# A change to a kernel

A Trainium2 kernel in Tile. Each change is traced through the code before it is run; then its result is given, and at the end why.

## The inputs

From the reference program:

~~~python
kernel_name = 'mk_recurrent_d1_jaxref_r4_bd9711'
_drawn_inputs = setup_inputs
def setup_inputs(seed: int=0):
    np.random.seed(seed)
    _w = jnp.asarray
    def _L0_attn_setup():
        import jax, jax.numpy as jnp
        import numpy as np
        BH = 32
        BW = 32
        key = jax.random.key(seed)
        k1, k2, k3, k4 = jax.random.split(key, 4)
        B, S, K, N = (2, 512, 1024, 1024)
        data = jax.random.normal(k1, (B, S, K), dtype=jnp.float32)
        weight = jax.random.normal(k2, (N, K), dtype=jnp.float32) * 0.02
        bias = jax.random.normal(k3, (N,), dtype=jnp.float32) * 0.02
        Nb, Kb = (N // BH, K // BW)
        block_on = jax.random.uniform(k4, (Nb, Kb)) < 0.3
        mask = jnp.repeat(jnp.repeat(block_on, BH, axis=0), BW, axis=1).astype(jnp.int32)
        return {'data': data, 'mask': mask, 'weight': weight, 'bias': bias}
    _L0_attn_in = _L0_attn_setup()
    def _L0_ffn_setup():
        import jax, jax.numpy as jnp
        import numpy as np
        import math
        B, S, IN, OUT = (4, 512, 1024, 1024)
        E, R, K = (8, 64, 128)
        SCALE = 64.0 / 64.0
        MULTIPLIER = 1.0
        key = jax.random.key(seed)
        ks = jax.random.split(key, 6)
        return {'x': jax.random.normal(ks[0], (B, S, IN), jnp.float32), 'W_org': jax.random.normal(ks[1], (OUT, IN), jnp.float32) * 0.02, 'lora_down': jax.random.normal(ks[2], (E, IN, R), jnp.float32) * 0.02, 'lora_up': jax.random.normal(ks[3], (E, R, OUT), jnp.float32) * 0.02, 'lora_keys': jax.random.normal(ks[4], (E, K), jnp.float32), 'Wq': jax.random.normal(ks[5], (K, IN), jnp.float32) * 0.02}
    _L0_ffn_in = _L0_ffn_setup()
    _d = {'L0_attn_data': _L0_attn_in['data'], 'L0_attn_mask': _L0_attn_in['mask'], 'L0_attn_weight': _L0_attn_in['weight'], 'L0_attn_bias': _L0_attn_in['bias'], 'L0_ffn_W_org': _L0_ffn_in['W_org'], 'L0_ffn_lora_down': _L0_ffn_in['lora_down'], 'L0_ffn_lora_up': _L0_ffn_in['lora_up'], 'L0_ffn_lora_keys': _L0_ffn_in['lora_keys'], 'L0_ffn_Wq': _L0_ffn_in['Wq']}
    _x0 = _d['L0_attn_data']
    _d['L0_attn_data'] = jax.random.normal(jax.random.fold_in(jax.random.key(seed), 1), (2, 1024, 1024), dtype=_x0.dtype)
    del _x0
    return _d
def setup_inputs(seed=0):
    import zlib
    import numpy as np
    out = dict(_drawn_inputs(seed))
    spreads = {}
    factors = {'L0_attn_bias': 8.0,
     'L0_ffn_lora_down': 8.0,
     'L0_ffn_lora_up': 8.0,
     'L0_ffn_lora_keys': 8.0,
     'L0_ffn_Wq': 8.0}
    for name, (base, spread) in spreads.items():
        noise = np.random.default_rng([zlib.crc32(name.encode()), seed]).standard_normal(out[name].shape)
        drawn = base * np.exp(spread * noise) if base else spread * noise
        out[name] = jnp.asarray(drawn.astype(out[name].dtype))
    for name, factor in factors.items():
        out[name] = (out[name] * factor).astype(out[name].dtype)
    return out
~~~

## The kernel

This version passes the check below. Lines that stand in the diff are not repeated here, as marked.

~~~python
import math
from contextlib import ExitStack
import concourse.bass as bass
import concourse.tile as tile
from concourse import mybir
from concourse._compat import with_exitstack
from concourse.masks import make_identity
F32 = mybir.dt.float32
F32R = mybir.dt.float32r
BF16 = mybir.dt.bfloat16
I32 = mybir.dt.int32
AF = mybir.ActivationFunctionType
ALU = mybir.AluOpType
AX = mybir.AxisListType
P = 128
B = 2
S = 1024
D = 1024
NKT = D // P
NH = 512
NQ = 256
# ... lines 22 to 27 stand in the diff
    tc: tile.TileContext,
    x: bass.AP,
    xT: bass.AP,
    mask: bass.AP,
    wT: bass.AP,
    bias: bass.AP,
    worgT: bass.AP,
    down: bass.AP,
    up: bass.AP,
    keysT: bass.AP,
    wqT: bass.AP,
    out: bass.AP,
):
    nc = tc.nc
    cpool = ctx.enter_context(tc.tile_pool(name="const", bufs=1))
    wpool = ctx.enter_context(tc.tile_pool(name="wslot", bufs=2))
    xpool = ctx.enter_context(tc.tile_pool(name="xg", bufs=2))
    cupool = ctx.enter_context(tc.tile_pool(name="cu", bufs=1))
    stash_p = ctx.enter_context(tc.tile_pool(name="stash", bufs=8))
    nat = ctx.enter_context(tc.tile_pool(name="nat", bufs=3))
    stage = ctx.enter_context(tc.tile_pool(name="stage", bufs=2))
    small = ctx.enter_context(tc.tile_pool(name="small", bufs=2))
    ps_acc = ctx.enter_context(tc.tile_pool(name="ps_acc", bufs=4, space=bass.MemoryType.PSUM))
    ps_w = ctx.enter_context(tc.tile_pool(name="ps_w", bufs=2, space=bass.MemoryType.PSUM))
    ps_s = ctx.enter_context(tc.tile_pool(name="ps_s", bufs=2, space=bass.MemoryType.PSUM))
    ident = cpool.tile([P, P], F32, name="ident")
    make_identity(nc, ident)
    ones_r = cpool.tile([P, P], F32R, name="ones_r")
    nc.vector.memset(ones_r.bitcast(F32), 1.0)
    inv_s = cpool.tile([P, 1], F32, name="inv_s")
    nc.vector.memset(inv_s, 1.0 / S)
    mhalf = cpool.tile([P, 1], F32, name="mhalf")
    nc.vector.memset(mhalf, -0.5)
    ebase = cpool.tile([P, E_], F32, name="ebase")
    nc.vector.memset(ebase, math.e)
    expand = cpool.tile([P, NKT * P], BF16, name="expand")
    nc.vector.memset(expand, 1.0)
    ex4 = expand.rearrange("p (kb i) -> p kb i", i=32)
    nc.gpsimd.affine_select(
        out=ex4, in_=ex4, compare_op=ALU.is_ge, fill=0.0, base=0,
        pattern=[[-4, 32], [0, 32]], channel_multiplier=1,
    )
    nc.gpsimd.affine_select(
        out=ex4, in_=ex4, compare_op=ALU.is_ge, fill=0.0, base=3,
        pattern=[[4, 32], [0, 32]], channel_multiplier=-1,
    )
    pick4 = cpool.tile([P, 4], F32, name="pick4")
    nc.vector.tensor_reduce(pick4, ident.rearrange("p (a j) -> p j a", j=4), AX.X, ALU.add)
    keys_sb = cpool.tile([P, E_], F32, name="keys_sb")
    bias_bc = cpool.tile([P, D], F32, name="bias_bc")
    wq_sb = cpool.tile([P, NKT, P], F32, name="wq_sb")
    m_sb = cpool.tile([P, NKT, 32], F32, name="m_sb")
    rstd = cpool.tile([P, B * TPB], F32, name="rstd")
# ... lines 81 to 193 stand in the diff
                mp[:, kt, :], lhsT=expand[:, kt * P : (kt + 1) * P],
# ... lines 195 to 200 stand in the diff
        st = stage.tile([P, NH], F32, name="ws", tag="st", bufs=6)
        nc.sync.dma_start(st, wT[kt * P : (kt + 1) * P, h * NH : (h + 1) * NH])
        nc.vector.tensor_tensor(
            st.rearrange("p (b i) -> p b i", i=32),
            st.rearrange("p (b i) -> p b i", i=32),
            m_sb[:, kt, 16 * h : 16 * (h + 1)].unsqueeze(2).to_broadcast([P, 16, 32]),
            ALU.mult,
        )
# ... lines 209 to 271 stand in the diff
        for c in range(4):
            st = stage.tile([P, NH], F32, name="us", tag="st", bufs=6)
            nc.sync.dma_start(st, up[c * P : (c + 1) * P, h * NH : (h + 1) * NH])
            s = csel[b][:, c : c + 1]
            hi = t[:, c, 0, :]
            nc.scalar.activation(hi, st, AF.Copy, scale=s)
            nc.vector.scalar_tensor_tensor(
# ... lines 279 to 314 stand in the diff
            nc.vector.tensor_tensor(o, ps, bias_bc[:, c0 : c0 + n], ALU.add)
        else:
            t = b * TPB + i
            nc.vector.scalar_tensor_tensor(
                o, ps, rstd[:, t : t + 1], bias_bc[:, c0 : c0 + n], ALU.mult, ALU.add
            )
# ... lines 321 to 425 stand in the diff
    a = {k: np.asarray(v) for k, v in inputs.items()}
    x = a["L0_attn_data"].reshape(B * S, D)
    mask = a["L0_attn_mask"].reshape(8, 4, 32, 32, 32).transpose(0, 3, 1, 2, 4).reshape(8, P, D)
    down = (
        a["L0_ffn_lora_down"].transpose(0, 2, 1).reshape(4, P, NKT, P).transpose(2, 1, 0, 3)
    )
    return {
        "x": x,
        "xT": x.T,
        "mask": mask,
        "wT": a["L0_attn_weight"].T,
        "bias": a["L0_attn_bias"],
        "worgT": a["L0_ffn_W_org"].T,
        "down": down,
        "up": a["L0_ffn_lora_up"].reshape(E_ * R_, D),
        "keysT": a["L0_ffn_lora_keys"].T,
        "wqT": a["L0_ffn_Wq"].T,
    }
def kernel(**inputs):
    import numpy as np
    import concourse.bacc as bacc
    from concourse.bass_utils import run_bass_kernel_spmd
    nc = bacc.Bacc("TRN2", target_bir_lowering=False, num_devices=1, dynamic_dma_scratch_size=SCRATCH)
    arrays, args = {}, []
    laid = _layout(inputs)
    for name in _ORDER:
        v = np.ascontiguousarray(laid[name])
        arrays[f"in_{name}_dram"] = v
        args.append(
            nc.dram_tensor(f"in_{name}_dram", v.shape, mybir.dt.from_np(v.dtype), kind="ExternalInput").ap()
        )
    args.append(nc.dram_tensor("out_0_dram", (B * S, D), F32, kind="ExternalOutput").ap())
    with tile.TileContext(nc, schedule_with_timeline_sim=True) as tc:
        kernel_body(tc, *args)
    r = run_bass_kernel_spmd(nc, [arrays], core_ids=[0])
    return r.results[0]["out_0_dram"].reshape(B, S, D)
SCRATCH = 1024
~~~

## The check

Each version is built for the chip and then run in the instruction-level simulator with its race detector on. The run must end, and the outputs must be finite and agree with the reference within bounds. A version can fail by a data race, a semaphore race, a deadlock, NaN or inf, wrong values, a read of memory that it has not written, or a refusal by the build. The simulator fills memory that was never written with NaN and refuses most reads of bytes that still belong to an earlier tile. Tile gives a tile its slot at its first write; tiles of one tag take their slots in the order in which the code first writes them, while other ready work may be reordered; a deadlock over slots is found when the kernel is built.

## Change 1, to the kernel above

~~~diff
--- before.py
+++ after.py
@@ -22,6 +22,7 @@
 TPB = S // P
 E_, R_, KQ = 8, 64, 128
 EPS = 1e-5
+NWARM = 13
 @with_exitstack
 def kernel_body(
     ctx: ExitStack,
@@ -81,113 +82,90 @@
     acc = [cpool.tile([P, D], F32, name=f"acc{b}", tag="acc") for b in range(B)]
     xg = {}
     negm = {}
-    def stats(t, xn):
-        st = small.tile([P, 2, 6], F32, name="st", bufs=3)
-        for h in range(2):
-            nc.vector.bn_stats(st[:, h, :], xn[:, h * NH : (h + 1) * NH])
+    stat = {}
+    def bn(t, xn, h):
+        if t not in stat:
+            stat[t] = small.tile([P, 2, 6], F32, name="st", bufs=4)
+        nc.vector.bn_stats(stat[t][:, h, :], xn[:, h * NH : (h + 1) * NH])
+    def rstd_of(t):
         mv = small.tile([P, 2], F32, name="mv", bufs=10)
-        nc.vector.bn_aggr(mv, st)
+        nc.vector.bn_aggr(mv, stat[t])
         ve = small.tile([P, 1], F32, name="ve", bufs=3)
-        nc.gpsimd.tensor_scalar(ve, mv[:, 1:2], EPS, None, ALU.add)
-        r = rstd[:, t : t + 1]
-        nc.gpsimd.tensor_tensor(r, ve, mhalf, ALU.pow)
+        nc.vector.tensor_scalar(ve, mv[:, 1:2], EPS, None, ALU.add)
+        nc.gpsimd.tensor_tensor(rstd[:, t : t + 1], ve, mhalf, ALU.pow)
+        negm[t] = mv[:, 0:1]
+    def shift_of(t):
         mr = small.tile([P, 1], F32, name="mr", bufs=3)
-        nc.gpsimd.tensor_scalar(mr, mv[:, 0:1], r, -1.0, ALU.mult, ALU.mult)
-        return mv[:, 0:1], mr
-    def normed(b, i, src, dst):
-        t = b * TPB + i
-        mean, mr = stats(t, src)
-        negm[t] = mean
-        nc.scalar.activation(dst, src, AF.Identity, bias=mr, scale=rstd[:, t : t + 1])
+        nc.vector.tensor_scalar(mr, negm[t], rstd[:, t : t + 1], -1.0, ALU.mult, ALU.mult)
+        stat[t] = mr
+    def norm(t, src, dst):
+        nc.scalar.activation(dst, src, AF.Identity, bias=stat[t], scale=rstd[:, t : t + 1])
     def nat_tile(b, i):
         t = b * TPB + i
         xn = nat.tile([P, D], F32, name="xnat", tag="nat")
         nc.sync.dma_start(xn, x[t * P : (t + 1) * P, :])
+        bn(t, xn, 0)
+        bn(t, xn, 1)
+        rstd_of(t)
+        shift_of(t)
         if i == 0:
-            normed(b, i, xn, acc[b])
+            norm(t, xn, acc[b])
         else:
-            normed(b, i, xn, xn)
+            norm(t, xn, xn)
             nc.vector.tensor_tensor(acc[b], acc[b], xn, ALU.add)
     def group(b, g):
         if (b, g) not in xg:
             xg[(b, g)] = xpool.tile([P, NKT, 2, NH], F32R, name="xgrp", tag="xg")
         return xg[(b, g)]
-    def tok_direct(b, i, xn):
-        t = b * TPB + i
-        for h in range(2):
-            nc.sync.dma_start(xn[:, h * NH : (h + 1) * NH], x[t * P : (t + 1) * P, h * NH : (h + 1) * NH])
-        normed(b, i, xn, xn)
-        g, j = divmod(i, 4)
+    turned = {}
+    def turn(key, src_cols):
+        pool, tag = ((ps_s, "ps_s"), (ps_w, "psw"))[len(turned) % 2]
+        pt = pool.tile([P, 4, P], F32, name="pt", tag=tag)
+        for k in range(4):
+            nc.tensor.transpose(pt[:, k, :], src_cols(k), ident)
+        turned[key] = pt
+    mean_ps = {}
+    def spread_means(b, g):
+        dh = stage.tile([P, 4, P], F32R, name="dh", tag="st", bufs=6)
+        dl = stage.tile([P, 4, P], F32R, name="dl", tag="st", bufs=6)
+        for j in range(4):
+            m = negm[b * TPB + 4 * g + j]
+            nc.vector.tensor_scalar(dh[:, j, :], ident, m, None, ALU.mult)
+            nc.vector.scalar_tensor_tensor(
+                dl[:, j, :], ident, m, dh[:, j, :].bitcast(F32), ALU.mult, ALU.subtract
+            )
+        ps = ps_s.tile([P, NH], F32, name="mean_ps", tag="ps_s")
+        nc.tensor.matmul(ps, lhsT=ones_r, rhs=dh.rearrange("p j t -> p (j t)"), start=True, stop=False)
+        nc.tensor.matmul(ps, lhsT=ones_r, rhs=dl.rearrange("p j t -> p (j t)"), start=False, stop=True)
+        mean_ps[(b, g)] = ps
+    def xprep(b, g, kt):
         dst = group(b, g)
-        cols = slice(j * P, (j + 1) * P)
-        for h in range(2):
-            pool, tag = ((ps_s, "ps_s"), (ps_w, "psw"))[h]
-            pt = pool.tile([P, 4, P], F32, name="pt", tag=tag)
-            for k in range(4):
-                kt = 4 * h + k
-                nc.tensor.transpose(pt[:, k, :], xn[:, kt * P : (kt + 1) * P], ident)
-            hi = dst[:, 4 * h : 4 * h + 4, 0, cols]
-            nc.scalar.copy(hi, pt)
-            nc.vector.tensor_tensor(dst[:, 4 * h : 4 * h + 4, 1, cols], pt, hi.bitcast(F32), ALU.subtract)
-    def turn_group(b, g, xs, sums):
-        dst = group(b, g)
-        for kt in range(NKT):
-            pool, tag = ((ps_s, "ps_s"), (ps_w, "psw"))[kt % 2]
-            pt = pool.tile([P, NH], F32, name="pt", tag=tag)
-            for j in range(4):
-                nc.tensor.transpose(pt[:, j * P : (j + 1) * P], xs[:, j, kt * P : (kt + 1) * P], ident)
-            hi = dst[:, kt, 0, :]
-            nc.scalar.activation(hi, pt, AF.Copy, accum_out=sums[:, kt : kt + 1])
-            nc.vector.tensor_tensor(dst[:, kt, 1, :], pt, hi.bitcast(F32), ALU.subtract)
-    mean_ps = {}
-    def mean_row(b, g):
-        mean_ps[(b, g)] = ps_s.tile([P, NH], F32, name="mean_ps", tag="ps_s")
-    def mean_tile(b, i):
-        t = b * TPB + i
-        g, j = divmod(i, 4)
-        dh = small.tile([P, P], F32R, name="dh")
-        dl = small.tile([P, P], F32R, name="dl")
-        nc.vector.tensor_scalar(dh, ident, negm[t], None, ALU.mult)
+        t0 = b * S + g * NH
+        st = stage.tile([P, NH], F32, name="xt", tag="st", bufs=6)
+        nc.sync.dma_start(st, xT[kt * P : (kt + 1) * P, t0 : t0 + NH])
+        nc.vector.tensor_tensor(st, st, mean_ps[(b, g)], ALU.subtract)
+        hi = dst[:, kt, 0, :]
+        nc.scalar.copy(hi, st)
+        nc.vector.tensor_tensor(dst[:, kt, 1, :], st, hi.bitcast(F32), ALU.subtract)
+    msum = {}
+    spread = {}
+    def mask_sum(qr, c, mt, eng):
+        if c == 0:
+            msum[qr] = small.tile([P, 2], F32, name="s2")
+        o = msum[qr][:, c : c + 1]
+        if eng is nc.scalar:
+            nc.scalar.activation(mt.bitcast(F32), mt, AF.Copy, accum_out=o)
+        else:
+            nc.vector.tensor_reduce(o, mt, AX.X, ALU.add)
+    def mask_spread(qr):
+        r4 = small.tile([P, 2, 4], BF16, name="r4")
         nc.vector.scalar_tensor_tensor(
-            dl, ident, negm[t], dh.bitcast(F32), ALU.mult, ALU.subtract
+            r4, msum[qr].unsqueeze(2).to_broadcast([P, 2, 4]), 0.0,
+            pick4.unsqueeze(1).to_broadcast([P, 2, 4]), ALU.is_gt, ALU.mult,
         )
-        o = mean_ps[(b, g)][:, j * P : (j + 1) * P]
-        nc.tensor.matmul(o, lhsT=ones_r, rhs=dh, start=True, stop=False)
-        nc.tensor.matmul(o, lhsT=ones_r, rhs=dl, start=False, stop=True)
-    def xprep(b, g, off, ntok):
-        dst = group(b, g)
-        nk = NH // ntok
-        t0 = b * S + g * NH + off
-        for k0 in range(0, NKT, nk):
-            st = stage.tile([P, nk, ntok], F32, name="xt", tag="st", bufs=6)
-            nc.sync.dma_start(
-                st,
-                xT[k0 * P : (k0 + nk) * P, t0 : t0 + ntok].rearrange(
-                    "(k p) t -> p k t", p=P
-                ),
-            )
-            mb = mean_ps[(b, g)][:, off : off + ntok].unsqueeze(1).to_broadcast([P, nk, ntok])
-            nc.vector.tensor_tensor(st, st, mb, ALU.subtract)
-            hi = dst[:, k0 : k0 + nk, 0, off : off + ntok]
-            nc.scalar.copy(hi, st)
-            nc.vector.tensor_tensor(
-                dst[:, k0 : k0 + nk, 1, off : off + ntok], st, hi.bitcast(F32), ALU.subtract
-            )
-    def mask_quarter(qr, hold=None):
-        s2 = small.tile([P, 2], F32, name="s2")
-        for c in range(2):
-            mt = hold[:, c, :] if hold is not None else nat.tile([P, D], I32, name="mt", tag="nat")
-            nc.sync.dma_start(mt, mask[2 * qr + c])
-            nc.scalar.activation(mt.bitcast(F32), mt, AF.Copy, accum_out=s2[:, c : c + 1])
-        on = small.tile([P, 2], F32, name="on")
-        nc.vector.tensor_scalar(on, s2, 0.0, None, ALU.is_gt)
-        r4 = small.tile([P, 2, 4], BF16, name="r4")
-        nc.vector.tensor_tensor(
-            r4,
-            on.unsqueeze(2).to_broadcast([P, 2, 4]),
-            pick4.unsqueeze(1).to_broadcast([P, 2, 4]),
-            ALU.mult,
-        )
+        spread[qr] = r4
+    def mask_apply(qr):
+        r4 = spread[qr]
         mp = ps_s.tile([P, NKT, 8], F32, name="mp", tag="ps_s")
         for kt in range(NKT):
             nc.tensor.matmul(
@@ -195,6 +173,13 @@
                 rhs=r4.rearrange("p a b -> p (a b)"), start=True, stop=True,
             )
         nc.vector.tensor_copy(m_sb[:, :, 8 * qr : 8 * (qr + 1)], mp)
+    def mask_part(qr, c):
+        mt = nat.tile([P, D], I32, name="mt", tag="nat")
+        nc.sync.dma_start(mt, mask[2 * qr + c])
+        mask_sum(qr, c, mt, nc.vector)
+        if c == 1:
+            mask_spread(qr)
+            mask_apply(qr)
     def new_slot():
         return wpool.tile([P, NKT, 2, NH], F32R, name="slot", tag="w")
     def s_chunk(dst, h, kt):
@@ -209,63 +194,53 @@
         hi = dst[:, kt, 0, :]
         nc.scalar.copy(hi, st)
         nc.vector.tensor_tensor(dst[:, kt, 1, :], st, hi.bitcast(F32), ALU.subtract)
-    def s_quarter(dst, qr, hold):
-        c0 = qr * NQ
-        cols = slice(c0 % NH, c0 % NH + NQ)
-        for k0 in range(0, NKT, 4):
-            nc.sync.dma_start(
-                hold[:, k0 : k0 + 4, :],
-                wT[k0 * P : (k0 + 4) * P, c0 : c0 + NQ].rearrange("(k p) n -> p k n", p=P),
-            )
-        for k0 in range(0, NKT, 2):
-            st = hold[:, k0 : k0 + 2, :]
-            for kt in range(k0, k0 + 2):
-                v = hold[:, kt, :].rearrange("p (b i) -> p b i", i=32)
-                eng = nc.gpsimd if qr == 1 or kt % 2 else nc.vector
-                eng.tensor_tensor(
-                    v, v, m_sb[:, kt, 8 * qr : 8 * (qr + 1)].unsqueeze(2).to_broadcast([P, 8, 32]), ALU.mult
-                )
-            hi = dst[:, k0 : k0 + 2, 0, cols]
-            nc.scalar.copy(hi, st)
-            nc.vector.tensor_tensor(dst[:, k0 : k0 + 2, 1, cols], st, hi.bitcast(F32), ALU.subtract)
     csel = {}
     def coeffs(b, sums=None):
-        mp = ps_s.tile([P, NKT], F32, name="mxp", tag="ps_s")
-        for kt in range(NKT):
-            nc.tensor.matmul(
-                mp[:, kt : kt + 1], lhsT=acc[b][:, kt * P : (kt + 1) * P], rhs=inv_s, start=True, stop=True
-            )
-        ms = small.tile([P, NKT], F32, name="ms")
-        if sums is None:
-            nc.vector.tensor_copy(ms, mp)
-        else:
-            nc.vector.scalar_tensor_tensor(ms, sums, 1.0 / S, mp, ALU.mult, ALU.add)
-        qp = ps_s.tile([P, 1], F32, name="qp", tag="ps_s")
-        for kt in range(NKT):
-            nc.tensor.matmul(
-                qp, lhsT=wq_sb[:, kt, :], rhs=ms[:, kt : kt + 1], start=kt == 0, stop=kt == NKT - 1
-            )
-        qb = small.tile([P, P], F32, name="qb", bufs=1)
-        nc.vector.tensor_copy(qb, qp.to_broadcast([P, P]))
-        sp = ps_s.tile([P, E_], F32, name="sp", tag="ps_s")
-        nc.tensor.matmul(sp, lhsT=qb, rhs=keys_sb, start=True, stop=True)
-        sc = small.tile([P, E_], F32, name="sc")
-        nc.vector.tensor_scalar(sc, sp, 1.0 / math.sqrt(KQ), None, ALU.mult)
-        mx = small.tile([P, 1], F32, name="mx")
-        nc.vector.tensor_reduce(mx, sc, AX.X, ALU.max)
-        nc.vector.tensor_scalar(sc, sc, mx, None, ALU.subtract)
-        ex = small.tile([P, E_], F32, name="ex")
-        nc.gpsimd.tensor_tensor(ex, ebase, sc, ALU.pow)
-        sm = small.tile([P, 1], F32, name="sm")
-        nc.vector.tensor_reduce(sm, ex, AX.X, ALU.add)
-        rs = small.tile([P, 1], F32, name="rs")
-        nc.vector.reciprocal(rs, sm)
-        nc.vector.tensor_scalar(ex, ex, rs, None, ALU.mult)
-        c = small.tile([P, 4], F32, name="c")
-        e2 = ex.rearrange("p (j two) -> p two j", two=2)
-        nc.vector.tensor_copy(c[0:64, :], e2[0:64, 0, :])
-        nc.vector.tensor_copy(c[64:128, :], e2[64:128, 1, :])
-        csel[b] = c
+        def mean():
+            mp = ps_s.tile([P, NKT], F32, name="mxp", tag="ps_s")
+            for kt in range(NKT):
+                nc.tensor.matmul(
+                    mp[:, kt : kt + 1], lhsT=acc[b][:, kt * P : (kt + 1) * P], rhs=inv_s, start=True, stop=True
+                )
+            ms = small.tile([P, NKT], F32, name="ms")
+            if sums is None:
+                nc.vector.tensor_copy(ms, mp)
+            else:
+                nc.vector.scalar_tensor_tensor(ms, sums, 1.0 / S, mp, ALU.mult, ALU.add)
+            csel[b] = ms
+        def query():
+            qp = ps_s.tile([P, 1], F32, name="qp", tag="ps_s")
+            for kt in range(NKT):
+                nc.tensor.matmul(
+                    qp, lhsT=wq_sb[:, kt, :], rhs=csel[b][:, kt : kt + 1], start=kt == 0, stop=kt == NKT - 1
+                )
+            qb = small.tile([P, P], F32, name="qb", bufs=1)
+            nc.vector.tensor_copy(qb, qp.to_broadcast([P, P]))
+            csel[b] = qb
+        def scores():
+            sp = ps_s.tile([P, E_], F32, name="sp", tag="ps_s")
+            nc.tensor.matmul(sp, lhsT=csel[b], rhs=keys_sb, start=True, stop=True)
+            sc = small.tile([P, E_], F32, name="sc")
+            nc.vector.tensor_scalar(sc, sp, 1.0 / math.sqrt(KQ), None, ALU.mult)
+            mx = small.tile([P, 1], F32, name="mx")
+            nc.vector.tensor_reduce(mx, sc, AX.X, ALU.max)
+            nc.vector.tensor_scalar(sc, sc, mx, None, ALU.subtract)
+            ex = small.tile([P, E_], F32, name="ex")
+            nc.gpsimd.tensor_tensor(ex, ebase, sc, ALU.pow)
+            csel[b] = ex
+        def soft():
+            ex = csel[b]
+            sm = small.tile([P, 1], F32, name="sm")
+            nc.vector.tensor_reduce(sm, ex, AX.X, ALU.add)
+            rs = small.tile([P, 1], F32, name="rs")
+            nc.vector.reciprocal(rs, sm)
+            c = small.tile([P, 4], F32, name="c")
+            e2 = ex.rearrange("p (j two) -> p two j", two=2)
+            for h in range(2):
+                q = slice(64 * h, 64 * (h + 1))
+                nc.vector.tensor_scalar(c[q, :], e2[q, h, :], rs[q, :], None, ALU.mult)
+            csel[b] = c
+        return mean, query, scores, soft
     cu = {}
     def scale_up(b, h):
         t = cupool.tile([P, 4, 2, NH], F32R, name="cut", tag="cu")
@@ -279,36 +254,48 @@
                 t[:, c, 1, :], st, s, hi.bitcast(F32), ALU.mult, ALU.subtract
             )
         cu[(b, h)] = t
-    def y_chunk(dst, b, h, kt):
+    staged = {}
+    def y_prep(b, h, kt):
         ds = stage.tile([P, 4, P], F32, name="ds", tag="st", bufs=6)
         nc.sync.dma_start(ds, down[kt])
+        ws = stage.tile([P, NH], F32, name="wo", tag="st", bufs=6)
+        nc.sync.dma_start(ws, worgT[kt * P : (kt + 1) * P, h * NH : (h + 1) * NH])
         dhi = stage.tile([P, 4, P], F32R, name="dhi", bufs=2)
         dlo = stage.tile([P, 4, P], F32R, name="dlo", bufs=2)
         nc.scalar.copy(dhi, ds)
         nc.vector.tensor_tensor(dlo, ds, dhi.bitcast(F32), ALU.subtract)
-        ws = stage.tile([P, NH], F32, name="wo", tag="st", bufs=6)
-        nc.sync.dma_start(ws, worgT[kt * P : (kt + 1) * P, h * NH : (h + 1) * NH])
+        staged[(b, h, kt)] = dhi, dlo, ws
+    def y_mul(b, h, kt):
+        dhi, dlo, ws = staged[(b, h, kt)]
         u = cu[(b, h)]
         ps = ps_w.tile([P, NH], F32, name="psw", tag="psw")
         for c in range(4):
             nc.tensor.matmul(ps, lhsT=dhi[:, c, :], rhs=u[:, c, 0, :], start=c == 0, stop=False)
             nc.tensor.matmul(ps, lhsT=dhi[:, c, :], rhs=u[:, c, 1, :], start=False, stop=False)
             nc.tensor.matmul(ps, lhsT=dlo[:, c, :], rhs=u[:, c, 0, :], start=False, stop=c == 3)
+        staged[(b, h, kt)] = ps, ws
+    def y_fin(dst, b, h, kt):
+        ps, ws = staged.pop((b, h, kt))
         nc.vector.tensor_tensor(ws, ws, ps, ALU.add)
         hi = dst[:, kt, 0, :]
         nc.scalar.copy(hi, ws)
         nc.vector.tensor_tensor(dst[:, kt, 1, :], ws, hi.bitcast(F32), ALU.subtract)
     stash = {}
-    def gemm(b, i, w, c0=0, n=NH):
+    def open_gemm(b, i, w, c0=0, n=NH):
         ps = ps_acc.tile([P, NH], F32, name="acc_ps", tag="acc_ps")[:, :n]
         g, j = divmod(i, 4)
         xs = xg[(b, g)]
         cols = slice(j * P, (j + 1) * P)
         wc = slice(c0, c0 + n)
-        for kt in range(NKT):
-            nc.tensor.matmul(ps, lhsT=xs[:, kt, 0, cols], rhs=w[:, kt, 0, wc], start=kt == 0, stop=False)
-            nc.tensor.matmul(ps, lhsT=xs[:, kt, 0, cols], rhs=w[:, kt, 1, wc], start=False, stop=False)
-            nc.tensor.matmul(ps, lhsT=xs[:, kt, 1, cols], rhs=w[:, kt, 0, wc], start=False, stop=kt == NKT - 1)
+        def part(k0, k1):
+            for kt in range(k0, k1):
+                nc.tensor.matmul(ps, lhsT=xs[:, kt, 0, cols], rhs=w[:, kt, 0, wc], start=kt == 0, stop=False)
+                nc.tensor.matmul(ps, lhsT=xs[:, kt, 0, cols], rhs=w[:, kt, 1, wc], start=False, stop=False)
+                nc.tensor.matmul(ps, lhsT=xs[:, kt, 1, cols], rhs=w[:, kt, 0, wc], start=False, stop=kt == NKT - 1)
+        return ps, part
+    def gemm(b, i, w, c0=0, n=NH):
+        ps, part = open_gemm(b, i, w, c0, n)
+        part(0, NKT)
         return ps
     def s_evac(o, ps, b, i, c0, n):
         if b == 0:
@@ -321,105 +308,349 @@
     def y_evac(o, ps, b, i):
         t = b * TPB + i
         nc.scalar.activation(o, ps, AF.Silu, scale=1.0 if b == 0 else rstd[:, t : t + 1])
-    def quarter_tile(b, h, i, w, qr):
+    def quarter_evac(i, qr, ps):
         if qr == 0:
-            stash[(b, h, i)] = stash_p.tile([P, NH], F32, name="stash", tag="stash")
+            stash[(0, 0, i)] = stash_p.tile([P, NH], F32, name="stash", tag="stash")
         c0 = qr * NQ
-        s_evac(stash[(b, h, i)][:, c0 : c0 + NQ], gemm(b, i, w, c0, NQ), b, i, h * NH + c0, NQ)
-    def phase_tile(kind, b, h, i, w, final):
-        t = b * TPB + i
-        if final:
-            res = stage.tile([P, NH], F32, name="res", tag="res", bufs=2)
-            nc.sync.dma_start(res, x[t * P : (t + 1) * P, h * NH : (h + 1) * NH])
-        ps = gemm(b, i, w)
-        if final:
-            mine = stage.tile([P, NH], F32, name="mine", tag="g", bufs=2)
-        else:
-            mine = stash_p.tile([P, NH], F32, name="stash", tag="stash")
+        s_evac(stash[(0, 0, i)][:, c0 : c0 + NQ], ps, 0, i, c0, NQ)
+    def tile_evac(kind, b, h, i, ps):
+        mine = stash_p.tile([P, NH], F32, name="stash", tag="stash")
         if kind == "s":
             s_evac(mine, ps, b, i, h * NH, NH)
         else:
             y_evac(mine, ps, b, i)
-        if not final:
-            stash[(b, h, i)] = mine
-            return
+        stash[(b, h, i)] = mine
+    def final_evac(kind, b, h, i, ps, res):
+        t = b * TPB + i
+        mine = stage.tile([P, NH], F32, name="mine", tag="g", bufs=2)
+        if kind == "s":
+            s_evac(mine, ps, b, i, h * NH, NH)
+        else:
+            y_evac(mine, ps, b, i)
         nc.vector.tensor_tensor(mine, mine, stash[(b, h, i)], ALU.mult)
         nc.vector.tensor_tensor(res, res, mine, ALU.add)
         nc.sync.dma_start(out[t * P : (t + 1) * P, h * NH : (h + 1) * NH], res)
-    def phase(kind, b, h, w, final, before):
+    pending = []
+    def flush():
+        while pending:
+            pending.pop(0)()
+    def phase(kind, b, h, w, final, jobs):
         for i in range(TPB):
-            for job in before.get(i, []):
+            t = b * TPB + i
+            if final:
+                res = stage.tile([P, NH], F32, name="res", tag="res", bufs=3)
+                nc.sync.dma_start(res, x[t * P : (t + 1) * P, h * NH : (h + 1) * NH])
+            ps = gemm(b, i, w)
+            flush()
+            if final:
+                pending.append(J(final_evac, kind, b, h, i, ps, res))
+            else:
+                pending.append(J(tile_evac, kind, b, h, i, ps))
+            for job in jobs(i):
                 job()
-            phase_tile(kind, b, h, i, w, final)
     J = lambda f, *a: (lambda: f(*a))
     s0 = new_slot()
     ramp = wpool.tile([P, 4, 2, D], F32, name="ramp", tag="w")
     mh = [ramp[:, q, :, :].bitcast(I32) for q in range(2)]
     wh = [ramp[:, 2 + q, :, :].rearrange("p a (k n) -> p (a k) n", n=NQ) for q in range(2)]
     xlate = cupool.tile([P, 4, D], F32, name="xlate", tag="cu")
-    xearly = [acc[0]] + [None] * 3
+    xr = [acc[0]] + [nat.tile([P, D], F32, name="xnat", tag="nat") for _ in range(3)]
+    xr += [xlate[:, j, :] for j in range(4)]
     sums = small.tile([P, NKT], F32, name="sums", bufs=1)
-    def early(i):
-        if i > 0:
-            xearly[i] = nat.tile([P, D], F32, name="xnat", tag="nat")
-        tok_direct(0, i, xearly[i])
-    early(0)
-    mask_quarter(0, mh[0])
-    s_quarter(s0, 0, wh[0])
-    early(1)
-    early(2)
-    nc.sync.dma_start(bias_bc, bias.partition_broadcast(P))
-    quarter_tile(0, 0, 0, s0, 0)
-    early(3)
-    quarter_tile(0, 0, 1, s0, 0)
-    mask_quarter(1, mh[1])
-    s_quarter(s0, 1, wh[1])
-    quarter_tile(0, 0, 2, s0, 0)
-    quarter_tile(0, 0, 3, s0, 0)
-    for j in range(4):
-        nc.sync.dma_start(xlate[:, j, :], x[(4 + j) * P : (5 + j) * P, :])
-        normed(0, 4 + j, xlate[:, j, :], xlate[:, j, :])
-        quarter_tile(0, 0, j, s0, 1)
-    nc.sync.dma_start(wq_sb, wqT.rearrange("(k p) q -> p k q", p=P))
-    nc.sync.dma_start(keys_sb, keysT)
-    turn_group(0, 1, xlate, sums)
-    for i in range(1, 4):
-        nc.vector.tensor_tensor(acc[0], acc[0], xearly[i], ALU.add)
-    y00 = new_slot()
-    coeffs(0, sums)
-    scale_up(0, 0)
-    for i in range(4, TPB):
-        phase_tile("s", 0, 0, i, s0, False)
-        y_chunk(y00, 0, 0, 2 * i - 8)
-        y_chunk(y00, 0, 0, 2 * i - 7)
-    y01 = new_slot()
-    jobs = {i: [J(y_chunk, y01, 0, 1, i)] for i in range(TPB)}
-    jobs[0].insert(0, J(scale_up, 0, 1))
-    jobs[1].append(J(mask_quarter, 2))
-    jobs[3].append(J(mask_quarter, 3))
-    phase("y", 0, 0, y00, True, jobs)
-    s1 = new_slot()
-    jobs = {i: [J(s_chunk, s1, 1, i), J(nat_tile, 1, i)] for i in range(TPB)}
-    phase("y", 0, 1, y01, False, jobs)
-    y11 = new_slot()
-    jobs = {i: [J(y_chunk, y11, 1, 1, i)] for i in range(TPB)}
-    jobs[0] = [J(coeffs, 1), J(scale_up, 1, 1)] + jobs[0]
-    def means(b, g):
-        mean_row(b, g)
-        for j in range(4):
-            mean_tile(b, 4 * g + j)
-    jobs[4] += [J(means, 1, 0), J(xprep, 1, 0, 0, NH)]
-    phase("s", 0, 1, s1, True, jobs)
-    jobs = {0: [J(means, 1, 1), J(xprep, 1, 1, 0, NH)]}
-    phase("s", 1, 1, s1, False, jobs)
-    y10 = new_slot()
-    jobs = {i: [J(y_chunk, y10, 1, 0, i)] for i in range(TPB)}
-    jobs[0].insert(0, J(scale_up, 1, 0))
-    phase("y", 1, 1, y11, True, jobs)
-    s0 = new_slot()
-    jobs = {i: [J(s_chunk, s0, 0, i)] for i in range(TPB)}
-    phase("y", 1, 0, y10, False, jobs)
-    phase("s", 1, 0, s0, True, {})
+    g0 = group(0, 0)
+    g1 = group(0, 1)
+    def x_load(i, parts=1):
+        n = D // parts
+        for h in range(parts):
+            nc.sync.dma_start(xr[i][:, h * n : (h + 1) * n], x[i * P : (i + 1) * P, h * n : (h + 1) * n])
+    def mask_load(q):
+        for c in range(2):
+            nc.sync.dma_start(mh[q][:, c, :], mask[2 * q + c])
+    def w_load(q, k0):
+        nc.sync.dma_start(
+            wh[q][:, k0 : k0 + 4, :],
+            wT[k0 * P : (k0 + 4) * P, q * NQ : (q + 1) * NQ].rearrange("(k p) n -> p k n", p=P),
+        )
+    def w_mul(q, kt, eng):
+        v = wh[q][:, kt, :].rearrange("p (b i) -> p b i", i=32)
+        eng.tensor_tensor(
+            v, v, m_sb[:, kt, 8 * q : 8 * (q + 1)].unsqueeze(2).to_broadcast([P, 8, 32]), ALU.mult
+        )
+    def w_hi(q, k0):
+        nc.scalar.copy(s0[:, k0 : k0 + 2, 0, q * NQ : (q + 1) * NQ], wh[q][:, k0 : k0 + 2, :])
+    def w_lo(q, k0):
+        c = slice(q * NQ, (q + 1) * NQ)
+        nc.vector.tensor_tensor(
+            s0[:, k0 : k0 + 2, 1, c], wh[q][:, k0 : k0 + 2, :], s0[:, k0 : k0 + 2, 0, c].bitcast(F32), ALU.subtract
+        )
+    def x_turn(i, h):
+        turn((i, h), lambda k: xr[i][:, (4 * h + k) * P : (4 * h + k + 1) * P])
+    def x_hi(i, h):
+        nc.scalar.copy(g0[:, 4 * h : 4 * h + 4, 0, i * P : (i + 1) * P], turned[(i, h)])
+    def x_lo(i, h):
+        c = slice(i * P, (i + 1) * P)
+        nc.vector.tensor_tensor(
+            g0[:, 4 * h : 4 * h + 4, 1, c], turned[(i, h)], g0[:, 4 * h : 4 * h + 4, 0, c].bitcast(F32), ALU.subtract
+        )
+    def x_stats(i):
+        bn(i, xr[i], 0)
+        bn(i, xr[i], 1)
+        rstd_of(i)
+    def x_norm(i, parts=1):
+        n = D // parts
+        for h in range(parts):
+            v = xr[i][:, h * n : (h + 1) * n]
+            nc.scalar.activation(v, v, AF.Identity, bias=stat[i], scale=rstd[:, i : i + 1])
+    def late_turn(kt):
+        turn(kt, lambda j: xlate[:, j, kt * P : (kt + 1) * P])
+    def late_split(kt):
+        pt = turned[kt].rearrange("p j t -> p (j t)")
+        hi = g1[:, kt, 0, :]
+        nc.scalar.activation(hi, pt, AF.Copy, accum_out=sums[:, kt : kt + 1])
+        nc.vector.tensor_tensor(g1[:, kt, 1, :], pt, hi.bitcast(F32), ALU.subtract)
+    def add_acc(i):
+        nc.vector.tensor_tensor(acc[0], acc[0], xr[i], ALU.add)
+    with tc.manual_schedule(engines={mybir.EngineType.PE, mybir.EngineType.DVE, mybir.EngineType.Activation, mybir.EngineType.Pool}):
+        x_load(0, 2)
+        mask_load(0)
+        x_load(1)
+        w_load(0, 0)
+        w_load(0, 4)
+        x_load(2)
+        x_load(3)
+        mask_load(1)
+        w_load(1, 0)
+        w_load(1, 4)
+        nc.sync.dma_start(bias_bc, bias.partition_broadcast(P))
+        for i in range(4, 8):
+            x_load(i)
+        nc.sync.dma_start(wq_sb, wqT.rearrange("(k p) q -> p k q", p=P))
+        nc.sync.dma_start(keys_sb, keysT)
+        warm = ps_acc.tile([P, 4, P], F32, name="warm", tag="acc_ps")
+        for _ in range(NWARM):
+            nc.tensor.matmul(warm, lhsT=ones_r, rhs=ones_r.unsqueeze(1).to_broadcast([P, 4, P]), start=True, stop=True)
+        x_stats(0)
+        shift_of(0)
+        mask_sum(0, 0, mh[0][:, 0, :], nc.vector)
+        x_norm(0, 2)
+        x_turn(0, 0)
+        x_turn(0, 1)
+        mask_sum(0, 1, mh[0][:, 1, :], nc.vector)
+        x_hi(0, 0)
+        x_hi(0, 1)
+        mask_spread(0)
+        x_lo(0, 0)
+        mask_apply(0)
+        for _ in range(NWARM):
+            nc.tensor.matmul(warm, lhsT=ones_r, rhs=ones_r.unsqueeze(1).to_broadcast([P, 4, P]), start=True, stop=True)
+        x_stats(1)
+        w_mul(0, 0, nc.vector)
+        w_mul(0, 1, nc.vector)
+        shift_of(1)
+        w_mul(0, 2, nc.vector)
+        w_mul(0, 3, nc.vector)
+        for kt in range(4, 8):
+            w_mul(0, kt, nc.gpsimd)
+        x_norm(1)
+        w_hi(0, 0)
+        x_turn(1, 0)
+        x_turn(1, 1)
+        w_hi(0, 2)
+        x_lo(0, 1)
+        w_lo(0, 0)
+        w_lo(0, 2)
+        x_hi(1, 0)
+        w_hi(0, 4)
+        x_hi(1, 1)
+        w_hi(0, 6)
+        x_stats(2)
+        p0, t0 = open_gemm(0, 0, s0, 0, NQ)
+        p1, t1 = open_gemm(0, 1, s0, 0, NQ)
+        t0(0, 4)
+        w_lo(0, 4)
+        shift_of(2)
+        x_norm(2)
+        x_lo(1, 0)
+        t0(4, 6)
+        t1(0, 4)
+        w_lo(0, 6)
+        x_lo(1, 1)
+        mask_sum(1, 0, mh[1][:, 0, :], nc.scalar)
+        t0(6, 8)
+        x_turn(2, 0)
+        x_turn(2, 1)
+        x_hi(2, 0)
+        x_hi(2, 1)
+        t1(4, 8)
+        x_stats(3)
+        x_lo(2, 0)
+        shift_of(3)
+        x_lo(2, 1)
+        mask_sum(1, 1, mh[1][:, 1, :], nc.scalar)
+        x_norm(3)
+        mask_spread(1)
+        mask_apply(1)
+        x_turn(3, 0)
+        x_turn(3, 1)
+        p2, t2 = open_gemm(0, 2, s0, 0, NQ)
+        t2(0, 8)
+        for kt in range(8):
+            w_mul(1, kt, nc.vector if kt < 4 else nc.gpsimd)
+        x_hi(3, 0)
+        x_hi(3, 1)
+        x_lo(3, 0)
+        x_lo(3, 1)
+        w_hi(1, 0)
+        w_lo(1, 0)
+        quarter_evac(0, 0, p0)
+        p3, t3 = open_gemm(0, 3, s0, 0, NQ)
+        t3(0, 8)
+        quarter_evac(1, 0, p1)
+        for k0 in range(2, 8, 2):
+            w_hi(1, k0)
+            w_lo(1, k0)
+        x_stats(4)
+        quarter_evac(2, 0, p2)
+        q0, u0 = open_gemm(0, 0, s0, NQ, NQ)
+        u0(0, 8)
+        bn(5, xr[5], 0)
+        shift_of(4)
+        x_norm(4)
+        bn(5, xr[5], 1)
+        rstd_of(5)
+        quarter_evac(3, 0, p3)
+        q1, u1 = open_gemm(0, 1, s0, NQ, NQ)
+        u1(0, 8)
+        bn(6, xr[6], 0)
+        shift_of(5)
+        x_norm(5)
+        bn(6, xr[6], 1)
+        rstd_of(6)
+        bn(7, xr[7], 0)
+        shift_of(6)
+        x_norm(6)
+        bn(7, xr[7], 1)
+        rstd_of(7)
+        quarter_evac(0, 1, q0)
+        shift_of(7)
+        x_norm(7)
+        add_acc(1)
+        add_acc(2)
+        quarter_evac(1, 1, q1)
+        add_acc(3)
+        q2, u2 = open_gemm(0, 2, s0, NQ, NQ)
+        u2(0, 8)
+        for kt in range(4):
+            late_turn(kt)
+        q3, u3 = open_gemm(0, 3, s0, NQ, NQ)
+        for kt in range(4):
+            late_split(kt)
+            u3(2 * kt, 2 * kt + 2)
+            late_turn(4 + kt)
+        quarter_evac(2, 1, q2)
+        late_split(4)
+        late_split(5)
+        quarter_evac(3, 1, q3)
+        late_split(6)
+        late_split(7)
+        mean, query, scores, soft = coeffs(0, sums)
+        y00 = new_slot()
+        y_prep(0, 0, 0)
+        q4, u4 = open_gemm(0, 4, s0)
+        u4(0, 2)
+        mean()
+        u4(2, 4)
+        query()
+        u4(4, 6)
+        scores()
+        u4(6, 8)
+        q5, u5 = open_gemm(0, 5, s0)
+        soft()
+        u5(0, 8)
+        scale_up(0, 0)
+        y_prep(0, 0, 1)
+        tile_evac("s", 0, 0, 4, q4)
+        y_mul(0, 0, 0)
+        y_mul(0, 0, 1)
+        tile_evac("s", 0, 0, 5, q5)
+        y_fin(y00, 0, 0, 0)
+        y_prep(0, 0, 2)
+        y_mul(0, 0, 2)
+        q6, u6 = open_gemm(0, 6, s0)
+        u6(0, 8)
+        y_fin(y00, 0, 0, 1)
+        y_prep(0, 0, 3)
+        y_mul(0, 0, 3)
+        y_fin(y00, 0, 0, 2)
+        y_prep(0, 0, 4)
+        y_mul(0, 0, 4)
+        y_fin(y00, 0, 0, 3)
+        tile_evac("s", 0, 0, 6, q6)
+        y_prep(0, 0, 5)
+        y_mul(0, 0, 5)
+        y_fin(y00, 0, 0, 4)
+        y_prep(0, 0, 6)
+        y_mul(0, 0, 6)
+        y_fin(y00, 0, 0, 5)
+        y_prep(0, 0, 7)
+        y_mul(0, 0, 7)
+        y_fin(y00, 0, 0, 6)
+        q7, u7 = open_gemm(0, 7, s0)
+        u7(0, 8)
+        y_fin(y00, 0, 0, 7)
+        pending.append(J(tile_evac, "s", 0, 0, 7, q7))
+        def mix_jobs(dst, b, h, i):
+            if i == 0:
+                y_prep(b, h, 0)
+            if i + 1 < NKT:
+                y_prep(b, h, i + 1)
+            y_mul(b, h, i)
+            pending.insert(0, J(y_fin, dst, b, h, i))
+        y01 = new_slot()
+        def jobs_b(i):
+            if i == 0:
+                yield J(scale_up, 0, 1)
+            yield J(mix_jobs, y01, 0, 1, i)
+            if 1 <= i <= 4:
+                yield J(mask_part, 2 + (i - 1) // 2, (i - 1) % 2)
+            if i >= 5:
+                yield J(nat_tile, 1, i - 5)
+        phase("y", 0, 0, y00, True, jobs_b)
+        s1 = new_slot()
+        def jobs_c(i):
+            yield J(s_chunk, s1, 1, i)
+            if i < 5:
+                yield J(nat_tile, 1, 3 + i)
+            if i == 6:
+                for step in coeffs(1):
+                    yield step
+            if i == 7:
+                yield J(scale_up, 1, 1)
+        phase("y", 0, 1, y01, False, jobs_c)
+        y11 = new_slot()
+        def jobs_d(i):
+            yield J(mix_jobs, y11, 1, 1, i)
+            if i == 3:
+                yield J(spread_means, 1, 0)
+            if i >= 4:
+                yield J(xprep, 1, 0, 2 * i - 8)
+                yield J(xprep, 1, 0, 2 * i - 7)
+        phase("s", 0, 1, s1, True, jobs_d)
+        def jobs_e(i):
+            if i == 0:
+                yield J(spread_means, 1, 1)
+            if i < 4:
+                yield J(xprep, 1, 1, 2 * i)
+                yield J(xprep, 1, 1, 2 * i + 1)
+            if i == 6:
+                yield J(scale_up, 1, 0)
+        phase("s", 1, 1, s1, False, jobs_e)
+        y10 = new_slot()
+        phase("y", 1, 1, y11, True, lambda i: [J(mix_jobs, y10, 1, 0, i)])
+        s0 = new_slot()
+        phase("y", 1, 0, y10, False, lambda i: [J(s_chunk, s0, 0, i)])
+        phase("s", 1, 0, s0, True, lambda i: [])
+        flush()
 _ORDER = ["x", "xT", "mask", "wT", "bias", "worgT", "down", "up", "keysT", "wqT"]
 def _layout(inputs):
     import numpy as np
~~~

### Trace

1. Hunks in order.
 - `NWARM = 13` is new.
 - Statistics split into `bn`, `rstd_of`, `shift_of`, `norm`: tags `st` (small, 4), `mv` 10, `ve` 3, `mr` 3.
 - `turn` alternates `ps_s`/`psw` banks. `spread_means` takes two `st` stage tiles and one `ps_s` bank. `xprep` does one kt at a time.
 - The mask work splits into `mask_sum`, `mask_spread`, `mask_apply`, `mask_part`; `s_quarter` goes and `w_mul`/`w_hi`/`w_lo` replace it.
 - `coeffs` returns four closures passing values through `csel[b]`.
 - `y_chunk` becomes `y_prep`, `y_mul`, `y_fin` with `staged`; `gemm` gains `open_gemm`/`part`.
 - Evacuations are queued in `pending`; `phase` takes a `jobs(i)` callable; `res` goes from 2 to 3 buffers.
 - The main body is hand-ordered under `tc.manual_schedule` for PE, DVE, Activation and Pool; DMAs from SP are outside it.

2. Statistics. For tile 0: `x_stats(0)` writes `stat[0]`, `mv`, `ve`, `rstd`; `shift_of(0)` then replaces `stat[0]` by `mr`; `x_norm(0, 2)` uses that `mr` as bias. For tiles 5 to 7 each `shift_of` follows its `rstd_of` and precedes its `x_norm`. Batch 1 keeps eight `mv` means (t = 8..15) alive in `negm` until `spread_means`; ten buffers hold them, and means 0..7 are last read by their `shift_of`. Closed.

3. Do the `ps_s` banks (2) stall in the fixed order? First writes: turn(0,0), mp0, turn(1,0), turn(2,0), mp1, turn(3,0), late 0, 2, 4, 6, mxp, qp, sp. turn(1,0) needs turn(0,0) free: `x_lo(0, 0)` stands earlier. turn(2,0) needs mp0's copy, inside `mask_apply(0)`. mp1 needs `x_lo(1, 0)`, earlier; turn(3,0) needs `x_lo(2, 0)`, earlier. late 4 follows `late_split(0)`. mxp needs late 4, split before `mean()`. No PE wait points at a later instruction.

4. `psw` (2): turns (0,1), (1,1), (2,1), (3,1), late 1, 3, 5, 7, then products. turn(2,1) needs `x_lo(0, 1)`, earlier. turn(3,1) needs `x_lo(1, 1)`, earlier. late 5 follows `late_split(1)`. Product 2 of y00 comes after `y_fin(y00, 0, 0, 0)`. In `mix_jobs`, product i follows the flush that ran `y_fin` of i-1. Closed.

5. `acc_ps` (4): warm, p0, p1, p2 fill it. p3 takes the bank of warm, whose last writes are the second warm loop on PE, long past. q0 comes after p0..p2 are evacuated, q4 after q0..q3, and q6 after q4 and q5. The warm operand `ones_r.unsqueeze(1).to_broadcast([P, 4, P])` gives 512 fp32 columns, one bank; the Trainium skill's PSUM page allows 512 output columns per matmul. `ones_r` was set by `nc.vector.memset`. No defect appears.

6. Does the `st` stage tag (6) run out? In phase D at i = 5 the held tiles are ws5 and ws6, which wait for `y_fin`; `ds6`, `xt2` and `xt3` are each consumed in the job that loads them. Slots come from the free pool, so two held tiles leave four to turn over. At i = 3 `dh` and `dl` join, still under six. `dhi`/`dlo` (2): `y_prep` of i+1 stands after `y_mul` of i-1. No stall.

7. Other pools. `acc[1]` shares acc[0]'s single slot and is first written by `nat_tile(1, 0)` in phase B, after `mean()` read acc[0]. `cut` follows the `xlate` turns; the next `scale_up` calls stand after the last `y_mul` of the previous one. `group(1, 0)` is first written at i = 4 of phase D, after gemms 0..3 read g0. `stash` (8): each `final_evac` of a phase is flushed before the next `tile_evac`. The small operands in `soft` start in matching quadrants: `c[q]`, `e2[q, h]`, `rs[q]`. Nothing fails here.

8. Weight slots (tag `w`, 2): ramp, s0, y00, y01, s1, y11, y10, s0. y00 takes ramp's slot after `w_lo(1, 6)`; y01 takes the old s0's after `u7(0, 8)`. Space and order allow this.

9. Is every kt of each weight tile written before the gemm that reads it? For y00, `y_fin(y00, 0, 0, 7)` is called directly before phase B. For y01 the writer is `pending.insert(0, J(y_fin, dst, b, h, i))`, so it runs only at a `flush()`. In phase B, job 0 queues y_fin 0, flushed after gemm 1; job 3 queues y_fin 3, flushed after gemm 4. Job 7 queues y_fin 7 and no i = 8 exists, so after phase B `pending` holds y_fin 7 and `final_evac` 7.

10. Does anything flush between phases B and C? The lines between are `s1 = new_slot()` and `def jobs_c`, neither of which flushes. Phase C at i = 0 is not final, so its first instructions are `ps = gemm(b, i, w)`, then `flush()`. That gemm has w = y01 and runs `part(0, NKT)`, including `rhs=w[:, kt, 0, wc]` with kt = 7. Only afterwards does `flush()` call y_fin 7, which writes `dst[:, 7, 0, :]` and `dst[:, 7, 1, :]`. In code order the read precedes the only write.

11. Can dependency tracking or scheduling rescue it? Tile derives its dependencies from the order of access as traced: the read has no earlier write of kt = 7, and y_fin's write becomes a write after that read. PE and DVE are also in manual order. So the matmuls at kt = 7 read y01's 4 KiB per partition for kt = 7 before any write under that name. Those bytes last held s0's kt = 7 weights, an earlier tile of tag `w`, so the read is of bytes that still belong to another tile and would be refused.

12. Same pattern elsewhere? y11's last `y_fin` is flushed in phase E's first trip, before its use in the next phase: safe. y10 is built during the y11 phase and read at once in the next: the same early read, later. `s_chunk` tiles s1 and s0 are written directly, not queued: safe.

13. Weighing. The slot orders close in steps 3 to 8, so no cycle or refusal appears first. The certain fault, met first, is gemm 0 of phase C reading y01 at kt = 7 ahead of its write; y10 repeats it. Were the read not refused, stale s0 weights would give wrong values for that tile, but the stated check stops at the read. The forecast is a read of bytes the tile never wrote.

Verdict before the run: it reads memory that it has not written, or goes out of bounds (chance of passing: 4 in 100).

### Result

The version read memory that it had not written, or went out of bounds.

~~~text
RuntimeError: Attempt to read data for sbuf tensor slot_1004 (id: 118) accessed memory that's potentially conflicting with
  - slot_114 (line 184, id: 20)
~~~

## Trying a fix

Steps 9 to 12 already find this. slot_1004 (id 118) is y01, read at kt = 7 before `y_fin` writes it; slot_114 (line 184, id 20) is the first s0, whose bytes y01 inherits. The repair completes the last chunk inside `mix_jobs`, which also covers y10.

~~~diff
--- before.py
+++ after.py
@@ -606,5 +606,8 @@
                 y_prep(b, h, i + 1)
             y_mul(b, h, i)
-            pending.insert(0, J(y_fin, dst, b, h, i))
+            if i + 1 < NKT:
+                pending.insert(0, J(y_fin, dst, b, h, i))
+            else:
+                y_fin(dst, b, h, i)
         y01 = new_slot()
         def jobs_b(i):
~~~

The kt = 7 halves of y01 and y10 are now written in code before the next phase's first gemm, so that gemm waits on them. `y_fin` follows its own `y_mul`, so the manual order gains no cycle, and ws7 and its PSUM bank are freed earlier in that order. No tile or slot is added. What remains is a fault in the later phases that the early stop hid; the pool orders recounted there close. Chance of passing: 90 in 100.

The patched version passed the check.

The pass confirms that the early read was the only fault that this check finds; the patched version was not run on a chip. The patch cures it at both y01 and y10, while earlier chunks stay queued. It gives up the deferral of the last chunk, also for y11, whose queued `y_fin` ran in time without it. No run tested y10 alone, and no other printed place needs mending.

## Why change 1 failed

For most reads, these matmuls' among them, the rule is that a tile's bytes must be written under its own name, earlier in code order, than the read; it is the check's, and Tile takes its dependencies from that order. Before the change, `y_chunk` wrote both halves of its chunk inside the job, so no chunk outlived its phase unwritten. A chip would be harmed too: with no write ahead of it, gemm 0 would use stale s0 weights for kt = 7 (not run).

The trace in hindsight. The trace's forecast was right. Steps 9 and 10 decided it and hold: `pending` keeps y_fin 7 and final_evac 7 after the last trip, and the next phase's gemm comes before its `flush()`. Recounted, the kt = 7 part is 2 × 512 × 4 = 4096 bytes per partition, as step 11 has it.

The result settles the question of step 11: neither dependency tracking nor scheduling rescued the read.

Step 12 follows from the same lines for y10, though the first run stopped before it could show that read.

To carry over. When a change turns a direct write into a queued job, follow each queued job, above all the one queued in the last trip of a loop, and check that it has run before the first read of what it writes.
